# Five semaphores credited one round at kernel start, with waits on them rebased, in a raw two-layer graph kernel

A Trainium2 kernel in raw Bass, reviewed for correctness before it was run.

## The reference

~~~python
import numpy as np
import jax
import jax.numpy as jnp
def _softmax(x, axis=-1):
    return jax.nn.softmax(x, axis=axis)
def _gelu(x):
    return jax.nn.gelu(x, approximate=True)
def _silu(x):
    return jax.nn.silu(x)
def _sigmoid(x):
    return jax.nn.sigmoid(x)
def _layernorm(x, axis=-1, eps=1e-05):
    m = jnp.mean(x, axis=axis, keepdims=True)
    v = jnp.var(x, axis=axis, keepdims=True)
    return (x - m) / jnp.sqrt(v + eps)
def _scatter_add(tgt, idx, src, axis=0):
    return tgt.at[idx].add(src)
def _segment_sum(src, seg, n):
    return jax.ops.segment_sum(src, seg, n)
kernel_name = 'mk_adj_preln_d2_adj_r2_16781a'
def setup_inputs(seed: int=0):
    np.random.seed(seed)
    _w = jnp.asarray
    def _rec_inputs():
        import jax
        import jax.numpy as jnp
        _gk = jax.random.key(seed)
        x = -0.0002928 + 1 * jax.random.normal(jax.random.fold_in(_gk, 1), (4096, 256), jnp.float32)
        _a = jax.random.bernoulli(jax.random.fold_in(_gk, 2), 0.000976562, (4096, 4096))
        _af = _a.astype(jnp.float32)
        adj = _af
        return (x, adj)
    x, adj = _rec_inputs()
    def _L0_gnn_setup():
        import jax, jax.numpy as jnp
        import numpy as np
        N = 4096
        D_IN = 256
        D_OUT = 256
        NEG_BIG = -9000000000000000.0
        key = jax.random.key(seed)
        kx, ka, kw, kb, kn, ke = jax.random.split(key, 6)
        x = jax.random.normal(kx, (N, D_IN), dtype=jnp.float32)
        adj = (jax.random.uniform(ka, (N, N)) > 0.9).astype(jnp.float32)
        stdv = 1.0 / np.sqrt(D_OUT)
        weight = jax.random.uniform(kw, (D_IN, D_OUT), minval=-stdv, maxval=stdv, dtype=jnp.float32)
        bias = jax.random.uniform(kb, (D_OUT,), minval=-stdv, maxval=stdv, dtype=jnp.float32)
        node_w = jax.random.uniform(kn, (D_IN, 1), minval=-1.0, maxval=1.0, dtype=jnp.float32)
        stdv_e = 1.0 / np.sqrt(D_IN)
        edge_w = jax.random.uniform(ke, (D_IN, D_IN), minval=-stdv_e, maxval=stdv_e, dtype=jnp.float32)
        return {'x': x, 'adj': adj, 'weight': weight, 'bias': bias, 'node_w': node_w, 'edge_w': edge_w}
    _L0_gnn_all = _L0_gnn_setup()
    _L0_gnn_in = {k: v for k, v in _L0_gnn_all.items() if k in ('weight', 'bias', 'node_w', 'edge_w')}
    del _L0_gnn_all
    def _L1_gnn_setup():
        import jax, jax.numpy as jnp
        import numpy as np
        N = 4096
        DIN = 256
        DOUT = 256
        key = jax.random.key(seed)
        k1, k2, k3 = jax.random.split(key, 3)
        H_in = jax.random.normal(k1, (N, DIN), dtype=jnp.float32)
        u = jax.random.uniform(k2, (N, N), dtype=jnp.float32)
        upper = (u < 0.005).astype(jnp.float32)
        upper = jnp.triu(upper, k=1)
        A = upper + upper.T
        limit = np.sqrt(6.0 / (DIN + DOUT)).astype(np.float32)
        W = jax.random.uniform(k3, (DIN, DOUT), dtype=jnp.float32, minval=-limit, maxval=limit)
        return {'H_in': H_in, 'A': A, 'W': W}
    _L1_gnn_all = _L1_gnn_setup()
    _L1_gnn_in = {k: v for k, v in _L1_gnn_all.items() if k in ('W',)}
    del _L1_gnn_all
    return {'x': x, 'adj': adj, 'L0_gnn_weight': _L0_gnn_in['weight'], 'L0_gnn_bias': _L0_gnn_in['bias'], 'L0_gnn_node_w': _L0_gnn_in['node_w'], 'L0_gnn_edge_w': _L0_gnn_in['edge_w'], 'L1_gnn_W': _L1_gnn_in['W']}
def reference(x, adj, L0_gnn_weight, L0_gnn_bias, L0_gnn_node_w, L0_gnn_edge_w, L1_gnn_W):
    import jax
    import jax.numpy as jnp
    def _L0_gnn_ref(x, adj, weight, bias, node_w, edge_w):
        import jax, jax.numpy as jnp
        import numpy as np
        N = 4096
        D_IN = 256
        D_OUT = 256
        NEG_BIG = -9000000000000000.0
        node_att = jax.nn.softmax(x @ node_w, axis=0)
        h = x @ edge_w
        e = h @ h.T
        e = jnp.where(adj > 0, e, NEG_BIG)
        edge_att = jax.nn.softmax(e, axis=1)
        combined_att = node_att * edge_att
        support = x @ weight
        output = adj * combined_att @ support
        return output + bias
    def _L1_gnn_ref(H_in, A, W):
        import jax, jax.numpy as jnp
        import numpy as np
        N = 4096
        DIN = 256
        DOUT = 256
        A_ = A + jnp.eye(A.shape[0], dtype=A.dtype)
        d_inv_sqrt = jax.lax.rsqrt(A_.sum(axis=1))
        A_norm = A_ * d_inv_sqrt[:, None] * d_inv_sqrt[None, :]
        H_out = jnp.matmul(jnp.matmul(A_norm, H_in), W)
        return jax.nn.relu(H_out)
    h = jnp.maximum(_layernorm(x, axis=-1), 0.0)
    x = x + _L0_gnn_ref(h, adj, L0_gnn_weight, L0_gnn_bias, L0_gnn_node_w, L0_gnn_edge_w)
    h = jnp.maximum(_layernorm(x, axis=-1), 0.0)
    x = x + _L1_gnn_ref(h, adj, L1_gnn_W)
    return x
_drawn_inputs = setup_inputs
def setup_inputs(seed=0):
    import zlib
    import numpy as np
    out = dict(_drawn_inputs(seed))
    spreads = {}
    factors = {'L0_gnn_weight': 8.0, 'L0_gnn_node_w': 8.0, 'L0_gnn_edge_w': 8.0}
    for name, (base, spread) in spreads.items():
        noise = np.random.default_rng([zlib.crc32(name.encode()), seed]).standard_normal(out[name].shape)
        drawn = base * np.exp(spread * noise) if base else spread * noise
        out[name] = jnp.asarray(drawn.astype(out[name].dtype))
    for name, factor in factors.items():
        out[name] = (out[name] * factor).astype(out[name].dtype)
    return out
~~~

## The kernel before

This version passed the check below.

~~~python
from contextlib import ExitStack
import concourse.bass as bass
from concourse import mybir
F32 = mybir.dt.float32
ALU = mybir.AluOpType
ACT = mybir.ActivationFunctionType
AX = mybir.AxisListType
P = 128
N = 4096
D = 256
T = N // P
KC = D // P
SC = 512
NS = N // SC
NEG_BIG = -9000000000000000.0
EPS = 1e-5
class Chain:
    def __init__(self, sem, per=0, base=0):
        self.sem, self.per, self.base, self.n = sem, per, base, 0
    def done(self, ins):
        self.n += 1
        ins.then_inc(self.sem, 1)
    def at(self, turn, k):
        return turn * self.per + (self.base + k)
    def link(self, eng, turn, ins):
        self.done(ins)
        eng.wait_ge(self.sem, self.at(turn, self.n))
def build(nc, x, adj, w0, bias, node_w, edge_w, w1, out):
    table = nc.dram_tensor("h1_scaled", [N, D], F32, kind="Internal").ap()
    adj_t = adj.rearrange("(t p) n -> t p n", p=P)
    table_t = table.rearrange("(t p) d -> t p d", p=P)
    out_t = out.rearrange("(t p) d -> t p d", p=P)
    with ExitStack() as ctx:
        def sb(name, shape, dt=F32):
            return ctx.enter_context(nc.sbuf_tensor(name, shape, dt))
        def ps(name):
            return ctx.enter_context(nc.psum_tensor(name, [P, SC], F32))
        def sem(name):
            return ctx.enter_context(nc.semaphore(name))
        X = sb("X", [P, T, D])
        QT = sb("QT", [P, KC, N])
        SUP = sb("SUP", [P, T, D])
        AT = sb("AT", [P, N])
        S = sb("S", [P, N])
        PT = sb("PT", [P, 2, SC])
        W0 = sb("W0", [P, KC, D])
        EW = sb("EW", [P, KC, D])
        W1 = sb("W1", [P, KC, D])
        NW = sb("NW", [P, KC])
        BIAS = sb("BIAS", [P, D])
        ident = sb("ident", [P, P])
        xc = sb("xc", [P, D])
        hn = sb("hn", [P, D])
        hT = sb("hT", [P, KC, P])
        qs = sb("qs", [P, KC, P])
        tmp = sb("tmp", [P, SC])
        Z = sb("Z", [P, T])
        NATT = sb("NATT", [P, T])
        DI = sb("DI", [P, T])
        sm = sb("sm", [P, 16])
        c1 = lambda i: sm[:, i:i + 1]
        psS = [ps(f"psS{i}") for i in range(2)]
        psT = [ps(f"psT{i}") for i in range(2)]
        psQ, psO, psZ = ps("psQ"), ps("psO"), ps("psZ")
        g_in = sem("g_inputs")
        g_adj = sem("g_adj")
        g_id = sem("g_identity")
        g_tab = sem("g_table")
        g_back = sem("g_table_back")
        g_out = sem("g_out")
        g_pool = sem("g_pool")
        dsem = [sem(f"g_dve{i}") for i in range(4)]
        asem = [sem(f"g_act{i}") for i in range(4)]
        psem = [sem(f"g_pe{i}") for i in range(4)]
        D1, D2, D3 = 10, 45, 3
        A1, A2, A3 = 3, 11, 9
        P1, P2, P3 = 2, 17, 18
        block = ctx.enter_context(nc.Block())
        def layernorm(v, ch, t, src, act_sem, act_at):
            ch.link(v, t, nc.vector.tensor_scalar_mul(xc[:], src, 1.0))
            ch.link(v, t, nc.vector.reduce_sum(c1(0), xc[:], AX.X))
            ch.link(v, t, nc.vector.tensor_scalar_mul(c1(1), c1(0), -1.0 / D))
            ch.link(v, t, nc.vector.tensor_scalar_add(xc[:], xc[:], c1(1)))
            ch.link(v, t, nc.vector.tensor_tensor_reduce(out=tmp[:, 0:D], in0=xc[:], in1=xc[:], scale=1.0, scalar=0.0,
                                                         op0=ALU.mult, op1=ALU.add, accum_out=c1(2)))
            ch.link(v, t, nc.vector.tensor_scalar(c1(3), c1(2), 1.0 / D, EPS, ALU.mult, ALU.add))
            v.wait_ge(act_sem, act_at)
            ch.link(v, t, nc.vector.reciprocal(c1(5), c1(4)))
            ch.link(v, t, nc.vector.tensor_scalar(hn[:], xc[:], c1(5), 0.0, ALU.mult, ALU.max))
        @block.sync
        def _(sp):
            sp.dma_start(X[:], x.rearrange("(t p) d -> p t d", p=P)).then_inc(g_in, 16)
            for dst, src in ((W0, w0), (EW, edge_w), (W1, w1)):
                sp.dma_start(dst[:], src.rearrange("(c p) n -> p c n", p=P)).then_inc(g_in, 16)
            with nc.allow_non_contiguous_dma(reason="256 values of the node weights"):
                sp.dma_start(NW[:], node_w.rearrange("(c p) o -> p (c o)", p=P)).then_inc(g_in, 16)
            sp.dma_start(BIAS[:], bias.rearrange("(o n) -> o n", o=1).broadcast_to([P, D])).then_inc(g_in, 16)
            with sp.Fori(0, T) as t:
                sp.wait_ge(dsem[2], t * D2)
                sp.dma_start(AT[:], adj_t[t]).then_inc(g_adj, 16)
                sp.wait_ge(dsem[2], t * D2 + D2)
                sp.dma_start(table_t[t], hn[:]).then_inc(g_tab, 16)
            sp.wait_ge(g_tab, 16 * T)
            sp.wait_ge(psem[2], T * P2)
            sp.dma_start(SUP[:], table.rearrange("(t p) d -> p t d", p=P)).then_inc(g_back, 16)
            with sp.Fori(0, T) as t:
                sp.wait_ge(psem[3], t * P3)
                sp.dma_start(AT[:], adj_t[t]).then_inc(g_adj, 16)
                sp.wait_ge(dsem[3], t * D3 + D3)
                sp.dma_start(out_t[t], hn[:]).then_inc(g_out, 16)
            sp.wait_ge(g_out, 16 * T)
        @block.gpsimd
        def _(g):
            g.memset(ident[:], 0.0).then_inc(g_id, 1)
            g.wait_ge(g_id, 1)
            g.affine_select(out=ident[:], in_=ident[:], compare_op=ALU.not_equal, fill=1.0, base=0,
                            pattern=[[-1, P]], channel_multiplier=1).then_inc(g_id, 1)
            g.wait_ge(dsem[1], 1)
            g.partition_all_reduce(c1(7), c1(6), P, bass.bass_isa.ReduceOp.max).then_inc(g_pool, 1)
            g.wait_ge(asem[1], 1)
            g.partition_all_reduce(c1(10), c1(9), P, bass.bass_isa.ReduceOp.add).then_inc(g_pool, 1)
        @block.vector
        def _(v):
            v.wait_ge(g_in, 96)
            ch = Chain(dsem[0], D1)
            with v.Fori(0, T) as t:
                ch.n = 0
                layernorm(v, ch, t, X[:, t, :], asem[0], t * A1 + 1)
                v.wait_ge(psem[0], t * P1 + 2)
                ch.done(nc.vector.tensor_copy(SUP[:, t, :], psO[:, 0:D]))
                ch.link(v, t, nc.vector.tensor_copy(Z[:, bass.ds(t, 1)], psZ[:, 0:1]))
                assert ch.n == D1
            ch = Chain(dsem[1])
            ch.link(v, 0, nc.vector.reduce_max(c1(6), Z[:], AX.X))
            v.wait_ge(g_pool, 1)
            ch.link(v, 0, nc.vector.tensor_scalar_mul(c1(8), c1(7), -1.0))
            v.wait_ge(g_pool, 2)
            ch.link(v, 0, nc.vector.reciprocal(c1(11), c1(10)))
            v.wait_ge(asem[1], 1)
            ch.link(v, 0, nc.vector.tensor_scalar_mul(NATT[:], NATT[:], c1(11)))
            ch = Chain(dsem[2], D2)
            with v.Fori(0, T) as t:
                ch.n = 0
                v.wait_ge(g_adj, t * 16 + 16)
                ch.done(nc.vector.tensor_copy(qs[:], QT[:, :, bass.ds(t * P, P)]))
                ch.link(v, t, nc.vector.reduce_sum(c1(12), AT[:], AX.X))
                for c in range(NS):
                    cs = slice(c * SC, (c + 1) * SC)
                    ch.link(v, t, nc.vector.tensor_scalar(tmp[:], AT[:, cs], 0.0, -NEG_BIG, ALU.is_gt, ALU.mult))
                    v.wait_ge(psem[2], t * P2 + c + 1)
                    ch.link(v, t, nc.vector.scalar_tensor_tensor(S[:, cs], AT[:, cs], 0.0, psS[c % 2][:], ALU.is_gt, ALU.mult))
                    ch.link(v, t, nc.vector.scalar_tensor_tensor(S[:, cs], tmp[:], NEG_BIG, S[:, cs], ALU.add, ALU.add))
                ch.link(v, t, nc.vector.reduce_max(c1(6), S[:], AX.X))
                ch.link(v, t, nc.vector.tensor_scalar_mul(c1(8), c1(6), -1.0))
                v.wait_ge(asem[2], t * A2 + 1)
                ch.link(v, t, nc.vector.tensor_tensor(S[:], S[:], AT[:], ALU.mult))
                ch.link(v, t, nc.vector.reciprocal(c1(10), c1(9)))
                ch.link(v, t, nc.vector.tensor_tensor(c1(11), c1(10), NATT[:, bass.ds(t, 1)], ALU.mult))
                v.wait_ge(psem[2], t * P2 + P2)
                ch.link(v, t, nc.vector.scalar_tensor_tensor(tmp[:, 0:D], psO[:, 0:D], c1(11), BIAS[:], ALU.mult, ALU.add))
                ch.link(v, t, nc.vector.tensor_tensor(X[:, t, :], X[:, t, :], tmp[:, 0:D], ALU.add))
                v.wait_ge(g_tab, t * 16)
                layernorm(v, ch, t, X[:, t, :], asem[2], t * A2 + 10)
                ch.link(v, t, nc.vector.tensor_scalar_add(c1(13), c1(12), 1.0))
                v.wait_ge(asem[2], t * A2 + 11)
                ch.link(v, t, nc.vector.reciprocal(c1(15), c1(14)))
                ch.done(nc.vector.tensor_copy(DI[:, bass.ds(t, 1)], c1(15)))
                ch.link(v, t, nc.vector.tensor_scalar_mul(hn[:], hn[:], c1(15)))
                assert ch.n == D2, ch.n
            ch = Chain(dsem[3], D3)
            v.wait_ge(g_back, 16)
            v.wait_ge(g_tab, 16 * T)
            with v.Fori(0, T) as t:
                ch.n = 0
                v.wait_ge(psem[3], t * P3 + 16)
                ch.link(v, t, nc.vector.tensor_tensor(xc[:], psO[:, 0:D], SUP[:, t, :], ALU.add))
                ch.link(v, t, nc.vector.tensor_scalar_mul(xc[:], xc[:], DI[:, bass.ds(t, 1)]))
                v.wait_ge(psem[3], t * P3 + P3)
                v.wait_ge(g_out, t * 16)
                ch.link(v, t, nc.vector.scalar_tensor_tensor(hn[:], psQ[:, 0:D], 0.0, X[:, t, :], ALU.max, ALU.add))
                assert ch.n == D3, ch.n
        @block.scalar
        def _(a):
            with a.Fori(0, T) as t:
                a.wait_ge(dsem[0], t * D1 + 6)
                nc.scalar.activation(c1(4), c1(3), ACT.Sqrt).then_inc(asem[0], 1)
                a.wait_ge(psem[0], t * P1 + 1)
                nc.scalar.copy(hT[:].rearrange("p c n -> p (c n)"), psT[0][:, 0:D]).then_inc(asem[0], 1)
                a.wait_ge(psem[0], t * P1 + 2)
                nc.scalar.copy(QT[:, :, bass.ds(t * P, P)], psQ[:, 0:D].rearrange("p (c n) -> p c n", c=KC)).then_inc(asem[0], 1)
            a.wait_ge(dsem[1], 2)
            nc.scalar.activation(NATT[:], Z[:], ACT.Exp, bias=c1(8), accum_out=c1(9)).then_inc(asem[1], 1)
            with a.Fori(0, T) as t:
                a.wait_ge(dsem[2], t * D2 + 28)
                nc.scalar.activation(S[:], S[:], ACT.Exp, bias=c1(8), accum_out=c1(9)).then_inc(asem[2], 1)
                for g in range(NS):
                    a.wait_ge(psem[2], t * P2 + 8 + g + 1)
                    nc.scalar.copy(PT[:, g % 2, :], psT[g % 2][:]).then_inc(asem[2], 1)
                a.wait_ge(dsem[2], t * D2 + 39)
                nc.scalar.activation(c1(4), c1(3), ACT.Sqrt).then_inc(asem[2], 1)
                a.wait_ge(dsem[2], t * D2 + 42)
                nc.scalar.activation(c1(14), c1(13), ACT.Sqrt).then_inc(asem[2], 1)
            with a.Fori(0, T) as t:
                for g in range(NS):
                    a.wait_ge(psem[3], t * P3 + g + 1 + (g > 0) * (g - 1))
                    nc.scalar.copy(PT[:, g % 2, :], psT[g % 2][:]).then_inc(asem[3], 1)
                a.wait_ge(psem[3], t * P3 + 17)
                nc.scalar.copy(hT[:].rearrange("p c n -> p (c n)"), psT[0][:, 0:D]).then_inc(asem[3], 1)
        @block.tensor
        def _(pe):
            pe.wait_ge(g_id, 2)
            pe.wait_ge(g_in, 96)
            def turn(src):
                for c in range(KC):
                    mm = nc.tensor.transpose(psT[0][:, c * P:(c + 1) * P], src[:, c * P:(c + 1) * P], ident[:])
                return mm
            with pe.Fori(0, T) as t:
                pe.wait_ge(dsem[0], t * D1 + 8)
                turn(hn).then_inc(psem[0], 1)
                pe.wait_ge(asem[0], t * A1 + 2)
                for d in range(KC):
                    for c in range(KC):
                        nc.tensor.matmul(psQ[:, d * P:(d + 1) * P], EW[:, c, d * P:(d + 1) * P], hT[:, c, :], start=c == 0, stop=c == KC - 1)
                for c in range(KC):
                    nc.tensor.matmul(psO[:, 0:D], hT[:, c, :], W0[:, c, :], start=c == 0, stop=c == KC - 1)
                for c in range(KC):
                    mm = nc.tensor.matmul(psZ[:, 0:1], hT[:, c, :], NW[:, c:c + 1], start=c == 0, stop=c == KC - 1)
                mm.then_inc(psem[0], 1)
                pe.wait_ge(asem[0], t * A1 + 3)
            def transposes(src, g):
                for k in range(SC // P):
                    b = g * (SC // P) + k
                    mm = nc.tensor.transpose(psT[g % 2][:, k * P:(k + 1) * P], src[:, b * P:(b + 1) * P], ident[:])
                return mm
            def products(g):
                for k in range(SC // P):
                    b = g * (SC // P) + k
                    mm = nc.tensor.matmul(psO[:, 0:D], PT[:, g % 2, k * P:(k + 1) * P], SUP[:, b, :], start=b == 0, stop=b == T - 1)
                return mm
            pe.wait_ge(dsem[0], T * D1)
            with pe.Fori(0, T) as t:
                pe.wait_ge(dsem[2], t * D2 + 2)
                for c in range(NS):
                    if c >= 2:
                        pe.wait_ge(dsem[2], t * D2 + 2 + 3 * (c - 2) + 2)
                    for k in range(KC):
                        mm = nc.tensor.matmul(psS[c % 2][:], qs[:, k, :], QT[:, k, c * SC:(c + 1) * SC], start=k == 0, stop=k == KC - 1)
                    mm.then_inc(psem[2], 1)
                pe.wait_ge(dsem[2], t * D2 + 29)
                transposes(S, 0).then_inc(psem[2], 1)
                for g in range(NS):
                    if g + 1 < NS:
                        if g >= 1:
                            pe.wait_ge(asem[2], t * A2 + 1 + g)
                        transposes(S, g + 1).then_inc(psem[2], 1)
                    pe.wait_ge(asem[2], t * A2 + 1 + g + 1)
                    mm = products(g)
                mm.then_inc(psem[2], 1)
            pe.wait_ge(g_back, 16)
            with pe.Fori(0, T) as t:
                pe.wait_ge(g_adj, t * 16 + 16 * (T + 1))
                pe.wait_ge(asem[3], t * A3)
                transposes(AT, 0).then_inc(psem[3], 1)
                for g in range(NS):
                    if g + 1 < NS:
                        if g >= 1:
                            pe.wait_ge(asem[3], t * A3 + g)
                        transposes(AT, g + 1).then_inc(psem[3], 1)
                    pe.wait_ge(asem[3], t * A3 + g + 1)
                    products(g).then_inc(psem[3], 1)
                pe.wait_ge(dsem[3], t * D3 + 2)
                turn(xc).then_inc(psem[3], 1)
                pe.wait_ge(asem[3], t * A3 + 9)
                for c in range(KC):
                    mm = nc.tensor.matmul(psQ[:, 0:D], hT[:, c, :], W1[:, c, :], start=c == 0, stop=c == KC - 1)
                mm.then_inc(psem[3], 1)
                pe.wait_ge(dsem[3], t * D3 + 3)
_INS = ["x", "adj", "L0_gnn_weight", "L0_gnn_bias", "L0_gnn_node_w", "L0_gnn_edge_w", "L1_gnn_W"]
def kernel(**inputs):
    import numpy as _np
    import concourse.bacc as _bacc
    from concourse import mybir as _mybir
    from concourse.bass_utils import run_bass_kernel_spmd as _run
    nc = _bacc.Bacc("TRN2", target_bir_lowering=False, num_devices=1)
    arrays, args = {}, []
    for name in _INS:
        a = _np.ascontiguousarray(inputs[name])
        arrays[f"in_{name}_dram"] = a
        args.append(nc.dram_tensor(f"in_{name}_dram", a.shape, _mybir.dt.from_np(a.dtype), kind="ExternalInput").ap())
    args.append(nc.dram_tensor("out_0_dram", (N, D), _mybir.dt.float32, kind="ExternalOutput").ap())
    build(nc, *args)
    r = _run(nc, [arrays], core_ids=[0])
    return r.results[0]["out_0_dram"]
~~~

## The change

The kernel runs two pre-layernorm graph layers on hand-written engine streams that are synchronised by per-trip semaphore counts. This version gives the semaphores that guard buffer reuse one full round of credit up front: the sync engine adds one trip's worth to `dsem[2]`, `psem[3]`, `asem[3]`, `g_tab` and `g_out` before its first load. Every wait on those semaphores then counts from one round higher, so "the previous user is done" has the same form on the first trip as on later ones. The arithmetic, the buffers and the instruction order stay as they were.

~~~diff
--- before.py
+++ after.py
@@ -88,28 +88,33 @@
             ch.link(v, t, nc.vector.reciprocal(c1(5), c1(4)))
             ch.link(v, t, nc.vector.tensor_scalar(hn[:], xc[:], c1(5), 0.0, ALU.mult, ALU.max))
         @block.sync
         def _(sp):
+            sp.sem_inc(dsem[2], D2)
+            sp.sem_inc(psem[3], P3)
+            sp.sem_inc(asem[3], A3)
+            sp.sem_inc(g_tab, 16)
+            sp.sem_inc(g_out, 16)
             sp.dma_start(X[:], x.rearrange("(t p) d -> p t d", p=P)).then_inc(g_in, 16)
             for dst, src in ((W0, w0), (EW, edge_w), (W1, w1)):
                 sp.dma_start(dst[:], src.rearrange("(c p) n -> p c n", p=P)).then_inc(g_in, 16)
             with nc.allow_non_contiguous_dma(reason="256 values of the node weights"):
                 sp.dma_start(NW[:], node_w.rearrange("(c p) o -> p (c o)", p=P)).then_inc(g_in, 16)
             sp.dma_start(BIAS[:], bias.rearrange("(o n) -> o n", o=1).broadcast_to([P, D])).then_inc(g_in, 16)
             with sp.Fori(0, T) as t:
-                sp.wait_ge(dsem[2], t * D2)
+                sp.wait_ge(dsem[2], t * D2 + D2)
                 sp.dma_start(AT[:], adj_t[t]).then_inc(g_adj, 16)
-                sp.wait_ge(dsem[2], t * D2 + D2)
+                sp.wait_ge(dsem[2], t * D2 + D2 + D2)
                 sp.dma_start(table_t[t], hn[:]).then_inc(g_tab, 16)
-            sp.wait_ge(g_tab, 16 * T)
+            sp.wait_ge(g_tab, 16 * (T + 1))
             sp.wait_ge(psem[2], T * P2)
             sp.dma_start(SUP[:], table.rearrange("(t p) d -> p t d", p=P)).then_inc(g_back, 16)
             with sp.Fori(0, T) as t:
-                sp.wait_ge(psem[3], t * P3)
+                sp.wait_ge(psem[3], t * P3 + P3)
                 sp.dma_start(AT[:], adj_t[t]).then_inc(g_adj, 16)
                 sp.wait_ge(dsem[3], t * D3 + D3)
                 sp.dma_start(out_t[t], hn[:]).then_inc(g_out, 16)
-            sp.wait_ge(g_out, 16 * T)
+            sp.wait_ge(g_out, 16 * (T + 1))
         @block.gpsimd
         def _(g):
             g.memset(ident[:], 0.0).then_inc(g_id, 1)
             g.wait_ge(g_id, 1)
@@ -137,9 +142,9 @@
             v.wait_ge(g_pool, 2)
             ch.link(v, 0, nc.vector.reciprocal(c1(11), c1(10)))
             v.wait_ge(asem[1], 1)
             ch.link(v, 0, nc.vector.tensor_scalar_mul(NATT[:], NATT[:], c1(11)))
-            ch = Chain(dsem[2], D2)
+            ch = Chain(dsem[2], D2, D2)
             with v.Fori(0, T) as t:
                 ch.n = 0
                 v.wait_ge(g_adj, t * 16 + 16)
                 ch.done(nc.vector.tensor_copy(qs[:], QT[:, :, bass.ds(t * P, P)]))
@@ -158,9 +163,9 @@
                 ch.link(v, t, nc.vector.tensor_tensor(c1(11), c1(10), NATT[:, bass.ds(t, 1)], ALU.mult))
                 v.wait_ge(psem[2], t * P2 + P2)
                 ch.link(v, t, nc.vector.scalar_tensor_tensor(tmp[:, 0:D], psO[:, 0:D], c1(11), BIAS[:], ALU.mult, ALU.add))
                 ch.link(v, t, nc.vector.tensor_tensor(X[:, t, :], X[:, t, :], tmp[:, 0:D], ALU.add))
-                v.wait_ge(g_tab, t * 16)
+                v.wait_ge(g_tab, t * 16 + 16)
                 layernorm(v, ch, t, X[:, t, :], asem[2], t * A2 + 10)
                 ch.link(v, t, nc.vector.tensor_scalar_add(c1(13), c1(12), 1.0))
                 v.wait_ge(asem[2], t * A2 + 11)
                 ch.link(v, t, nc.vector.reciprocal(c1(15), c1(14)))
@@ -168,16 +173,16 @@
                 ch.link(v, t, nc.vector.tensor_scalar_mul(hn[:], hn[:], c1(15)))
                 assert ch.n == D2, ch.n
             ch = Chain(dsem[3], D3)
             v.wait_ge(g_back, 16)
-            v.wait_ge(g_tab, 16 * T)
+            v.wait_ge(g_tab, 16 * (T + 1))
             with v.Fori(0, T) as t:
                 ch.n = 0
-                v.wait_ge(psem[3], t * P3 + 16)
+                v.wait_ge(psem[3], t * P3 + P3 + 16)
                 ch.link(v, t, nc.vector.tensor_tensor(xc[:], psO[:, 0:D], SUP[:, t, :], ALU.add))
                 ch.link(v, t, nc.vector.tensor_scalar_mul(xc[:], xc[:], DI[:, bass.ds(t, 1)]))
-                v.wait_ge(psem[3], t * P3 + P3)
-                v.wait_ge(g_out, t * 16)
+                v.wait_ge(psem[3], t * P3 + P3 + P3)
+                v.wait_ge(g_out, t * 16 + 16)
                 ch.link(v, t, nc.vector.scalar_tensor_tensor(hn[:], psQ[:, 0:D], 0.0, X[:, t, :], ALU.max, ALU.add))
                 assert ch.n == D3, ch.n
         @block.scalar
         def _(a):
@@ -190,22 +195,22 @@
                 nc.scalar.copy(QT[:, :, bass.ds(t * P, P)], psQ[:, 0:D].rearrange("p (c n) -> p c n", c=KC)).then_inc(asem[0], 1)
             a.wait_ge(dsem[1], 2)
             nc.scalar.activation(NATT[:], Z[:], ACT.Exp, bias=c1(8), accum_out=c1(9)).then_inc(asem[1], 1)
             with a.Fori(0, T) as t:
-                a.wait_ge(dsem[2], t * D2 + 28)
+                a.wait_ge(dsem[2], t * D2 + D2 + 28)
                 nc.scalar.activation(S[:], S[:], ACT.Exp, bias=c1(8), accum_out=c1(9)).then_inc(asem[2], 1)
                 for g in range(NS):
                     a.wait_ge(psem[2], t * P2 + 8 + g + 1)
                     nc.scalar.copy(PT[:, g % 2, :], psT[g % 2][:]).then_inc(asem[2], 1)
-                a.wait_ge(dsem[2], t * D2 + 39)
+                a.wait_ge(dsem[2], t * D2 + D2 + 39)
                 nc.scalar.activation(c1(4), c1(3), ACT.Sqrt).then_inc(asem[2], 1)
-                a.wait_ge(dsem[2], t * D2 + 42)
+                a.wait_ge(dsem[2], t * D2 + D2 + 42)
                 nc.scalar.activation(c1(14), c1(13), ACT.Sqrt).then_inc(asem[2], 1)
             with a.Fori(0, T) as t:
                 for g in range(NS):
-                    a.wait_ge(psem[3], t * P3 + g + 1 + (g > 0) * (g - 1))
+                    a.wait_ge(psem[3], t * P3 + P3 + g + 1 + (g > 0) * (g - 1))
                     nc.scalar.copy(PT[:, g % 2, :], psT[g % 2][:]).then_inc(asem[3], 1)
-                a.wait_ge(psem[3], t * P3 + 17)
+                a.wait_ge(psem[3], t * P3 + P3 + 17)
                 nc.scalar.copy(hT[:].rearrange("p c n -> p (c n)"), psT[0][:, 0:D]).then_inc(asem[3], 1)
         @block.tensor
         def _(pe):
             pe.wait_ge(g_id, 2)
@@ -238,16 +243,16 @@
                     mm = nc.tensor.matmul(psO[:, 0:D], PT[:, g % 2, k * P:(k + 1) * P], SUP[:, b, :], start=b == 0, stop=b == T - 1)
                 return mm
             pe.wait_ge(dsem[0], T * D1)
             with pe.Fori(0, T) as t:
-                pe.wait_ge(dsem[2], t * D2 + 2)
+                pe.wait_ge(dsem[2], t * D2 + D2 + 2)
                 for c in range(NS):
                     if c >= 2:
-                        pe.wait_ge(dsem[2], t * D2 + 2 + 3 * (c - 2) + 2)
+                        pe.wait_ge(dsem[2], t * D2 + D2 + 2 + 3 * (c - 2) + 2)
                     for k in range(KC):
                         mm = nc.tensor.matmul(psS[c % 2][:], qs[:, k, :], QT[:, k, c * SC:(c + 1) * SC], start=k == 0, stop=k == KC - 1)
                     mm.then_inc(psem[2], 1)
-                pe.wait_ge(dsem[2], t * D2 + 29)
+                pe.wait_ge(dsem[2], t * D2 + D2 + 29)
                 transposes(S, 0).then_inc(psem[2], 1)
                 for g in range(NS):
                     if g + 1 < NS:
                         if g >= 1:
@@ -258,20 +263,20 @@
                 mm.then_inc(psem[2], 1)
             pe.wait_ge(g_back, 16)
             with pe.Fori(0, T) as t:
                 pe.wait_ge(g_adj, t * 16 + 16 * (T + 1))
-                pe.wait_ge(asem[3], t * A3)
+                pe.wait_ge(asem[3], t * A3 + A3)
                 transposes(AT, 0).then_inc(psem[3], 1)
                 for g in range(NS):
                     if g + 1 < NS:
                         if g >= 1:
-                            pe.wait_ge(asem[3], t * A3 + g)
+                            pe.wait_ge(asem[3], t * A3 + A3 + g)
                         transposes(AT, g + 1).then_inc(psem[3], 1)
-                    pe.wait_ge(asem[3], t * A3 + g + 1)
+                    pe.wait_ge(asem[3], t * A3 + A3 + g + 1)
                     products(g).then_inc(psem[3], 1)
                 pe.wait_ge(dsem[3], t * D3 + 2)
                 turn(xc).then_inc(psem[3], 1)
-                pe.wait_ge(asem[3], t * A3 + 9)
+                pe.wait_ge(asem[3], t * A3 + A3 + 9)
                 for c in range(KC):
                     mm = nc.tensor.matmul(psQ[:, 0:D], hT[:, c, :], W1[:, c, :], start=c == 0, stop=c == KC - 1)
                 mm.then_inc(psem[3], 1)
                 pe.wait_ge(dsem[3], t * D3 + 3)
~~~

## The check

The check is the build for the chip, then a run in the instruction-level simulator with its race detector on. The run must end, and the outputs must be finite and agree with the reference within bounds. The ways it can end:

A. it passes
B. a data race: two accesses to the same memory (SBUF, PSUM or DRAM) that nothing orders, a PSUM bank conflict among them
C. a semaphore race: a wait that different increments can meet, or an increment or clear that is not ordered with a wait and can change what the wait sees
D. deadlock or hang: instructions wait on each other for ever, whether the build finds the cycle, the simulator stops, or the run times out
E. NaN or inf turns up in an output or on the way
F. wrong values: finite, but they differ from the reference by more than the check allows
G. a read of memory that was never written or still holds another tile's data, or an access out of bounds
H. the build refuses the kernel: no space, an operand or instruction that the hardware rules do not allow, or a check of the builder such as low-precision accumulation
I. the chip stops the program with an error

## The review, before the run

Only semaphore values change. The risks are a wait left on the old base, an increment that can overtake the credit, and a rule about mixed producers.

**`dsem[2]` (credit 45).**
- `Chain(dsem[2], D2, D2)` makes `at` return 45t + 45 + k, so every `link` in the trip moves, including those inside `layernorm`.
- ACT waits 28, 39 and 42 gain `D2`. PE waits +2, +2+3(c-2)+2 and +29 gain `D2`.
- SP waits 45t+45 before loading `AT` and 45t+90 before storing `hn`. At t=0 the first is met by the credit alone and the second needs all 45 vector increments. No old-base wait remains.

**`psem[3]` (credit 18).**
- SP waits 18t+18, DVE 18t+34 and 18t+36, ACT 18t+18+{1,2,4,...,14} and 18t+35.
- PE makes 8 transpose, 8 product, 1 turn and 1 matmul increments, which is 18 per trip. The transpose of group g≥1 is increment 2g, matching `g + 1 + (g > 0) * (g - 1)`.

**`asem[3]` (credit 9).**
- PE waits 9t+9, 9t+9+g, 9t+9+g+1 and 9t+18.
- ACT makes 8 copies plus one `hT` copy, which is 9 per trip.

**`g_tab` and `g_out` (credit 16 each).**
- Final value is 16 + 32·16 = 528 = `16 * (T + 1)`, the value awaited at the end.
- DVE's `t * 16 + 16` means stores 0..t-1 have landed, as before.
- Store t is issued only after DVE finishes trip t, and DVE waits for store t before it rewrites `hn` in trip t+1. One store is in flight per semaphore, so partial DMA increments cannot satisfy a wait early.

**Can a real increment overtake the credit?** All five `sem_inc` stand first in SP's program, before any `dma_start`.
- DVE's first `dsem[2]` increment follows `v.wait_ge(g_adj, t * 16 + 16)`, so it follows an SP load issued after the credits.
- PE's first `psem[3]` increment follows `g_back` and `g_adj` at 16·33, both SP transfers.
- ACT's first `asem[3]` increment follows `psem[3]` ≥ 19, so it follows PE.
- Each two-producer semaphore therefore has ordered producers. No round-zero wait can be met by the other producer, since that producer starts only after it.

**Unprimed semaphores.** `dsem[0]`, `dsem[1]`, `dsem[3]`, `asem[0..2]`, `psem[0..2]`, `g_adj`, `g_back`, `g_in`, `g_pool` and `g_id` keep base 0 on both sides. `layernorm` in the second loop still waits `asem[2]` at 11t+10, correctly unshifted.

**Deadlock.** Each trip-0 wait equal to a credit is met by the credit alone. The rest need the same predecessors as before.

**Buffer reuse.**
- `AT` is reloaded in loop one after the whole vector trip, and in loop two after all of PE's trip.
- `hn` is guarded by `g_tab` and then `g_out`.
- `SUP` is reloaded after `psem[2]` reaches `T * P2`.
- `PT`, `psT`, `psS` and `psO` keep their relative waits, so the ordering in PSUM is unchanged.

**Shapes, numerics, initialisation.** These are untouched, and the earlier version passed.

**Least trusted place.** `sp.sem_inc(g_tab, 16)` and `sp.sem_inc(g_out, 16)` credit DMA semaphores from a sequencer. The Trainium skill's page "DMA: Bandwidth & Descriptors" advises a dedicated DMA semaphore that is zero at first DMA use, with waits in multiples of 16. These start at 16, though all values remain multiples of 16. A strict tool could object to this, or to one-step increments of 45, 18 and 9. By ordering alone, SP credits before it issues the DMAs, so no ambiguous wait exists.

A 81%, B 2%, C 8%, D 2%, E 0.5%, F 1%, G 0.5%, H 4%, I 1%.

Forecast: A

## The result

The version passed the check.

## Which parts matter

Each of these was run through the same check:

- the change without its part at lines 92 to 103 (from `sp.dma_start(X[:], x.rearrange("(t p) d -> p t d", p=P)).then_inc(g_in`) of the kernel before: deadlocked ("DeadlockException: Deadlock detected! / simulate(): machine quiescent with 24 timeline(s) still parked — deadlock: /   core 0 I-228: parked on SemWait { wait: SyncWait { sync_type: semaphore, id: 109, ant_name: Some("g_dve2"), wait_mode: sem_ge_reg, wait_value: None, wait_reg: Some("DVE_tmp_225") }, receive_overhead_ns: 7 }")
- the change without its part at lines 194 to 207 (from `a.wait_ge(dsem[2], t * D2 + 28)`) of the kernel before: failed with a data race ("RaceCondition: Single-core race (core 0) / WRITE(sm) without proper synchronization with prior op WRITE(sm) which is Activation instruction #97, but this WRITE is only synchronized with Activation instructions through #95. / Prior Instruction I-539 : ACT Activation wait:S[g_dve1]>=2 out=[dt.float32@NATT_set:[[32, 128], [1, 32]], dt.float32@sm_set+9:[[16, 128], [1, 1]]] in=[dt.float32@Z_set:[[32, 128], [1, 32]], dt.float32@sm_set+8:[[16, 128], [1, 1]], 1, 0] func=ActivationFunctionType.Exp  update:S[g_act1]++1")
- the change without its part at lines 262 to 273 (from `pe.wait_ge(asem[3], t * A3)`) of the kernel before: failed with a data race ("PsumBankConflict: PSUM bank conflict (core 0): Activation READ(psT0) and the earlier PE WRITE(psT0) both use PSUM bank 2, partitions 0-31, and nothing orders them: the earlier instruction is PE instruction #2896 and engine Activation is only synchronized with PE instructions through #2884. Two engines may not access one 2048-byte PSUM bank within the same 32-partition quadrant at the same time, reads included and whether or not their bytes overlap (here partitions 0-127 on PE and 0-127 on Activation): the bank is one single-ported RAM per partition and t")

## Why

Five semaphores start one round higher, and every wait on them moved up by the same round. Each difference between a wait and the increments it needs is therefore the same as in the earlier version, which passed. Three runs, each with one part left out, show what happens when a share of the waits or the credits is missing.

**The credits.** The part at lines 92 to 103 holds the five `sem_inc` lines, SP's two loop-one waits on `dsem[2]`, and the `g_tab` wait after that loop. Without it the run deadlocked with a wait on `g_dve2` held in a `DVE_tmp` register.

Counted out for trip 0 of the second vector loop, the copy to `qs` and the `reduce_sum` give `dsem[2]` two increments. The `link` after that `reduce_sum` then waits for 45 + 2 = 47. In code order every further vector increment of `dsem[2]` stands after that wait, so DVE waits for its own later instructions. SP loads `AT` and waits for 45, PE waits for 47 and ACT for 73, all behind DVE. With `sp.sem_inc(dsem[2], D2)` the same wait is met at 45 + 2.

**ACT's waits.** Leaving out the part at lines 194 to 207 restores the old values of ACT's waits on `dsem[2]` and `psem[3]` while the credits stay. The wait for 28 is then below the credit of 45 and holds back nothing in trip 0. The run reported a race on `sm`, with Activation instruction #97 as the earlier write.

ACT has 3 instructions in each of 32 trips, 96 in all, so #97 is the `Exp` over `Z` with `accum_out=c1(9)`. The later writer is not printed. The only other write of `c1(9)` is the `Exp` over `S`, so that is very likely the one. With `t * D2 + D2 + 28` it waits for 73, and DVE gets there only after `v.wait_ge(asem[1], 1)`, which orders it after #97.

**PE's waits in the last loop.** Leaving out the part at lines 262 to 273 restores the old values of PE's waits on `asem[3]`. In trip 0 all of them are at most 9, which the credit alone meets. The run reported a bank conflict on `psT0`, naming PE instruction #2896 and saying that ACT was synchronised only through #2884.

The first two PE loops hold 32·10 + 32·80 = 2880 instructions. Numbers 2881 to 2884 are therefore group 0's transposes in trip 0. Next come group 1's transposes, group 0's products, and 2893 to 2896, group 2's transposes into `psT[0]`. ACT's copy of group 0, which waits only for #2884, reads that bank, and nothing orders that read with those transposes. The line `pe.wait_ge(asem[3], t * A3 + A3 + g)` with g = 1 waits for 10, which is the credit plus ACT's first copy.

**`hn` and its stores.** `v.wait_ge(g_tab, t * 16 + 16)` and `v.wait_ge(g_out, t * 16 + 16)` require the credit and t completed stores. At the old value, trip 1's wait for 16 would be met by the credit. Without the `g_tab` credit, DVE's trip-0 wait stands before its layernorm, while SP's store 0 stands after a wait for that whole vector trip, so each would wait for the other. Both cases are not run.

**Credit before increments.** The `sem_inc` lines stand first in SP's stream. DVE's first `dsem[2]` increment needs SP's `AT` load, PE's first `psem[3]` increment needs `g_back`, and ACT's first `asem[3]` increment needs `psem[3]` at 19. So no real increment comes before its credit.

No run isolates DVE's part, nor any single credit. The passing run covers them only together.

## On a chip

The Trainium skill's page "DMA: Bandwidth & Descriptors" says that a DMA semaphore must be 0 at its first DMA use, while `g_tab` and `g_out` hold 16 before their first store. The simulator accepted this. The skill's page "Trainium Kernel Development and Optimization" lists increments of 1 for compute semaphores, while the other three credits are single increments of 45, 18 and 9. Nothing shown says how a chip treats either departure.

## The review in hindsight

The forecast was right. The deciding step was listing the waits of each credited semaphore against increments per trip: 45 for `dsem[2]`, 18 for `psem[3]`, 9 for `asem[3]`, 16 for the two store semaphores. It found "No old-base wait remains" for `dsem[2]`, and the other lists show none either. The runs without ACT's part and without PE's `asem[3]` part confirm that leaving those waits on the old base breaks the kernel.

The second step was the order of the credits. The review named, for `dsem[2]`, `psem[3]` and `asem[3]`, the SP transfer or engine that must come first, instead of relying on `sem_inc` standing first in the text alone. That closed the semaphore-race letter, to which it still gave 8%.

Its least trusted place, the credits on the DMA semaphores `g_tab` and `g_out`, drew no objection from the build or the simulator. The check did not run on a chip, so the doubt remains there. No real flaw stands out in the counts.

## What to carry to other kernels

When a semaphore gets a starting credit, list every wait on it on every engine and move each by exactly that credit. A wait left at its old value can be met too early and give a race or a bank conflict, while waits moved without the credit can deadlock. A credit on a DMA semaphore goes against the rule given under On a chip, and this pass does not show that it is safe there. Then show that each real increment comes after the credit by following a chain of waits back to the engine that gives it. Helpers such as `Chain` hide many waits behind one base argument, so count those as well.
